# A change to a kernel

A Trainium2 kernel in raw Bass. Each change is traced through the code before it is run; then its result is given, and at the end why.

## The inputs

The reference program's inputs, by name, type and shape:

~~~text
x: float32 [12500, 16]
src: int32 [412500]
dst: int32 [412500]
edge_attr_8: float32 [412500, 8]
edge_weight: float32 [412500]
node_vec1: float32 [12500, 1]
L0_gnn_W_msg_tp: float32 [16, 8, 16]
L0_gnn_W_msg_lin: float32 [16, 16]
L0_gnn_W_upd_tp: float32 [16, 16, 16]
L0_gnn_W_upd_lin: float32 [16, 16]
L1_gnn_weight_matrix: float32 [8, 16, 16]
L1_gnn_bias: float32 [16]
L2_gnn_node_enc_w0: float32 [16, 64]
L2_gnn_node_enc_b0: float32 [64]
L2_gnn_node_enc_w1: float32 [64, 64]
L2_gnn_node_enc_b1: float32 [64]
L2_gnn_node_enc_g: float32 [64]
L2_gnn_node_enc_beta: float32 [64]
L2_gnn_edge_enc_w0: float32 [8, 64]
L2_gnn_edge_enc_b0: float32 [64]
L2_gnn_edge_enc_w1: float32 [64, 64]
L2_gnn_edge_enc_b1: float32 [64]
L2_gnn_edge_enc_g: float32 [64]
L2_gnn_edge_enc_beta: float32 [64]
L2_gnn_edge_blk_w0: float32 [2, 192, 64]
L2_gnn_edge_blk_b0: float32 [2, 64]
L2_gnn_edge_blk_w1: float32 [2, 64, 64]
L2_gnn_edge_blk_b1: float32 [2, 64]
L2_gnn_edge_blk_g: float32 [2, 64]
L2_gnn_edge_blk_beta: float32 [2, 64]
L2_gnn_node_blk_w0: float32 [2, 128, 64]
L2_gnn_node_blk_b0: float32 [2, 64]
L2_gnn_node_blk_w1: float32 [2, 64, 64]
L2_gnn_node_blk_b1: float32 [2, 64]
L2_gnn_node_blk_g: float32 [2, 64]
L2_gnn_node_blk_beta: float32 [2, 64]
L2_gnn_dec_w0: float32 [64, 64]
L2_gnn_dec_b0: float32 [64]
L2_gnn_dec_w1: float32 [64, 16]
L2_gnn_dec_b1: float32 [16]
L3_gnn_W1: float32 [32, 16]
L3_gnn_b1: float32 [32]
L3_gnn_W2: float32 [16, 32]
L3_gnn_b2: float32 [16]
~~~

## The kernel

This version passes the check below. Parts that the changes do not touch are left out, as marked.

~~~python
from contextlib import ExitStack
import numpy as np
import concourse.bass as bass
from concourse import mybir
F32 = mybir.dt.float32
BF16 = mybir.dt.bfloat16
I32 = mybir.dt.int32
FP8 = mybir.dt.float8e4
ALU = mybir.AluOpType
ACT = mybir.ActivationFunctionType
AX = mybir.AxisListType
N = 12500
E = 412500
P = 125
WIN = 64
S = 6
# ... lines 17 to 23 left out
LANES = 128
BLOCK_T = 30
BLOCK = P * BLOCK_T
BLOCKS = E // BLOCK
SPAN = 3
CELLS = 35
OWN, SPILL = 33, 34
# ... lines 31 to 42 left out
        self.sem, self.base, self.steps = sem, base, list(steps)
        assert len(set(self.steps)) == len(self.steps), self.steps
        self.n = len(self.steps)
    def at(self, step, i):
        return i * self.n + (self.base + self.steps.index(step) + 1)
# ... lines 48 to 77 left out
def _gnn(nc, ctx, ins, out):
    def sb(name, shape, dt=F32, at=None):
        return (at or ctx).enter_context(nc.sbuf_tensor(name, shape, dt))
    def sem(name):
        return ctx.enter_context(nc.semaphore(name))
# ... lines 83 to 126 left out
    earlier = sb("earlier", [P, P])
    ident128 = sb("ident128", [LANES, LANES])
    iota128 = sb("iota128", [LANES, LANES])
# ... lines 130 to 175 left out
    with ExitStack() as st:
# ... lines 177 to 318 left out
        def _(pool):
# ... lines 320 to 339 left out
            pool.tensor_copy(iota128[:, :], iota128_i[:, :]).then_inc(consts, 1)
# ... lines 341 to 355 left out
            pool.tensor_scalar(ramp128[:, :], iota128[:, :], lane[:, 0:1], None, ALU.subtract).then_inc(consts, 1)
# ... lines 357 to 467 left out
    edge_block = dict(src=ins["src"].rearrange("(k p t) -> k p t", p=P, t=BLOCK_T),
                      dst=ins["dst"].rearrange("(k p t) -> k p t", p=P, t=BLOCK_T),
                      weight=ins["edge_weight"].rearrange("(k p t) -> k p t", p=P, t=BLOCK_T),
                      attr=ins["edge_attr_8"].rearrange("(k p t) a -> k p (t a)", p=P, t=BLOCK_T))
# ... lines 472 to 477 left out
    TURNS = [(t, min(t + 4, BLOCK_T)) for t in range(0, BLOCK_T, 4)]
    HOTS = [(0, 9), (9, 18), (18, 27), (27, CELLS)]
# ... lines 480 to 484 left out
    def sorted_message(name, table, agg_src, agg_dst, agg_spill):
        with ExitStack() as st:
# ... lines 487 to 506 left out
            bv = Chain(sem(f"{name}_sum_v"), 0, ["upper", "top", "diagonal", "above", "lower", "shift", "last", "high",
                                                 "middle", "low"]
                       + [f"hot{g}" for g in range(len(HOTS))] + ["same", "repeats", "repeated", "to_spare", "if_repeated", "spill_at", "spill_from"])
            bt = Chain(sem(f"{name}_sum_t"), 0, ["rows"] + [f"added{g}" for g in range(len(HOTS))] + ["merged"])
            bs = Chain(sem(f"{name}_sum_s"), 0, ["weights", "gaps", "attrs", "rows_out"]
                       + [f"{w}{g}" for g in range(len(HOTS)) for w in ("away", "ready", "target")] + ["merged_out"])
            added, sooner_made = sem(f"{name}_added"), sem(f"{name}_sooner_made")
# ... lines 514 to 517 left out
            srcE, dstE = tiles("src", [P, BLOCK_T], I32), tiles("dst", [P, BLOCK_T], I32)
            wE, attrE = tiles("wt", [P, BLOCK_T]), tiles("attr", [P, BLOCK_T * A])
            firstA = tiles("first", [LANES, 1], I32)
            window = tiles("window", [LANES, AF])
            own, low, gap, to_own = (tile(x, [P, BLOCK_T]) for x in ("own", "low", "gap", "to_own"))
            blk = tile("blk", [P, BLOCK_T], I32)
            cell, within, rank, slot = (tile(x, [P, BLOCK_T]) for x in ("cell", "within", "rank", "slot"))
            source = tiles("source", [P, BLOCK_T])
            dlo, low_row, place_ = tiles("dlo", [P, BLOCK_T]), tiles("low_row", [P, BLOCK_T]), tiles("place", [P, BLOCK_T])
            targets_ = tiles("targets", [LANES, SLOTS // 2], BF16)
            away, ready_ = tile("away", [LANES, 9, LANES]), tile("ready", [LANES, 1])
            across = tile("across", [P, BLOCK_T])
            hot_c = tile("hot_c", [P, BLOCK_T, SPILL], BF16)
            picked = tile("picked", [P, BLOCK_T, SPILL])
            lates, lates16 = tile("lates", [P, 1]), tile("lates16", [P, 1], BF16)
            spill_rank, spill_gap = tile("spill_rank", [P, BLOCK_T]), tile("spill_gap", [P, BLOCK_T])
            sooner = tile("sooner", [P, BLOCK_T, BLOCK_T])
            hot_d = tile("hot_d", [P, BLOCK_T, LANES], BF16)
            turned = tiles("turned", [LANES, BLOCK_T, P])
            pair = tile("pair", [P, BLOCK_T, BLOCK_T])
            prod = tile("prod", [P, BLOCK_T, F, A])
            summed = tile("summed", [P, BLOCK_T, F])
            rec = tiles("rec", [P, BLOCK_T, REC])
            index = tiles("index", [P, BLOCK_T], I32)
            base_, most, over, dump = (tile(x, [P, 1]) for x in ("base", "most", "over", "dump"))
            late = tile("late", [P, BLOCK_T])
            empty = tile("empty", [LANES, CELLS, REC])
            slots = tiles("slots", [LANES, CELLS, REC])
            back = tiles("back", [LANES, 1])
            shift = tiles("shift", [LANES, LANES])
            upper, top, lower = (tile(x, [LANES, CELLS]) for x in ("upper", "top", "lower"))
            hot = tile("hot", [LANES, CELLS, LANES])
            thirds = tile("thirds", [LANES, CELLS, SPAN, F])
            diagonal, same, repeats = (tile(x, [LANES, LANES]) for x in ("diagonal", "same", "repeats"))
            repeated, aside = tile("repeated", [LANES, 1]), tile("aside", [LANES, 1])
            spill_at = tiles("spill_at", [LANES, 1], I32)
            merged = tiles("merged", [LANES, 2 * F])
            lists = tiles("lists", [LANES, LISTS])
            rows_t = tiles("rows_t", [CELLS, 2 * LANES], BF16)
            blank = tile("blank", [1, 512])
            total = tile("total", [LANES, CHUNKS * F])
            far = tile("far", [1, 1])
            acc = [st.enter_context(nc.psum_tensor(f"{name}_acc{b}", [LANES, 512], F32)) for b in range(4)]
            ps_y = [st.enter_context(nc.psum_tensor(f"{name}_y{b}", [LANES, 512], F32)) for b in range(2)]
            ps_turn = st.enter_context(nc.psum_tensor(f"{name}_turn", [LANES, 512], F32))
# ... lines 563 to 568 stand in the diff
            def attrs_of(k, x):
                return per_parity(k, x, 48, 0)
            def writes_of(k, x):
                return per_parity(k, x, 16 * BLOCK_T, 0)
            def slots_of(k, x):
                return per_parity(k, x, 32, 0)
            def inside(k):
                return not isinstance(k, int) or k < BLOCKS
            LAST = f"prod{len(TURNS) - 1}"
            block = st.enter_context(nc.Block())
            @block.sync
            def _(sp):
                sp.wait_ge(ready, 2)
                def ends_(k, x, before):
                    u = bass.ds(k, 1)
                    if before >= 2:
                        sp.wait_ge(av.sem, av.end(k - 2))
                        sp.sem_inc(sp_tick, 1)
                    sp.dma_start(srcE[x][:, :], edge_block["src"][u].squeeze(0)).then_inc(ends_in[x], 16)
                    sp.dma_start(dstE[x][:, :], edge_block["dst"][u].squeeze(0)).then_inc(ends_in[x], 16)
                    sp.dma_start(firstA[x][:, :], dst_block[u, 0:1].broadcast_to([LANES, 1])).then_inc(ends_in[x], 16)
                def attrs_(k, x, before):
                    u = bass.ds(k, 1)
                    if before >= 2:
                        sp.wait_ge(cv.sem, cv.at(LAST, k - 2))
                        sp.sem_inc(sp_tick, 1)
                        sp.wait_ge(cs.sem, cs.at("attrs", k - 2))
                        sp.sem_inc(sp_tick, 1)
                    sp.dma_start(wE[x][:, :], edge_block["weight"][u].squeeze(0)).then_inc(attrs_in[x], 16)
                    sp.dma_start(attrE[x][:, :], edge_block["attr"][u].squeeze(0)).then_inc(attrs_in[x], 16)
                    at = first_target(sp, u)
                    sp.dma_start(window[x][:, :], table[bass.ds(at, LANES), :]).then_inc(attrs_in[x], 16)
                    sp.dma_start(records_k[u].squeeze(0), empty[:, :, :].rearrange("p c f -> p (c f)")).then_inc(filled[x], 16)
                def slots_(k, x, before):
                    b = bass.ds(k, 1)
                    sp.wait_ge(written[x], writes_of(k, x))
                    sp.sem_inc(sp_tick, 1)
                    if before >= 2:
                        sp.wait_ge(bt.sem, bt.end(k - 2))
                        sp.sem_inc(sp_tick, 1)
                        sp.wait_ge(bv.sem, bv.end(k - 2))
                        sp.sem_inc(sp_tick, 1)
                        sp.wait_ge(bs.sem, bs.at(f"target{len(HOTS) - 1}", k - 2))
# ... lines 612 to 614 left out
                def store(k, x, before):
# ... lines 616 to 618 left out
                    sp.wait_ge(bv.sem, bv.at("spill_from", k))
# ... lines 620 to 629 left out
                    sp.wait_ge(bs.sem, bs.at(f"target{len(HOTS) - 1}", k))
# ... lines 631 to 646 left out
            def _(pool):
                def body(k, x, before):
# ... lines 649 to 654 left out
                    for t in range(BLOCK_T):
# ... lines 656 to 660 left out
                def spill(k, x, before):
                    pool.wait_ge(bv.sem, bv.at("spill_at", k))
# ... lines 663 to 665 left out
                    if before:
                        pool.wait_ge(added, k * 16)
                        pool.sem_inc(pool_tick, 1)
                    pool.indirect_dma_start(
                        agg_spill, bass.IndirectOffsetOnAxis(ap=spill_at[x][:, 0:1], axis=0), merged[x][:, F:2 * F],
                        None, compute_op=ALU.add).then_inc(added, 16)
                pool.memset(sooner[:, :, :], 1.0).then_inc(sooner_made, 1)
                pool.wait_ge(sooner_made, 1)
                pool.affine_select(out=sooner[:, :, :], in_=sooner[:, :, :], compare_op=ALU.is_gt, fill=0.0,
                                   base=0, pattern=[[1, BLOCK_T], [-1, BLOCK_T]], channel_multiplier=0).then_inc(sooner_made, 1)
                in_pairs(pool, BLOCKS, 0, body)
                for k in (BLOCKS - 2, BLOCKS - 1):
                    spill(k, k % 2, k)
                pool.wait_ge(added, 16 * BLOCKS)
            @block.vector
            def _(dve):
                def place(k, x, before):
                    src_, dst_ = srcE[x][:, :], dstE[x][:, :]
                    dve.wait_ge(ends_in[x], ends_of(k, x))
                    if before:
                        dve.wait_ge(av.sem, av.end(k - 1))
                    if before >= 2:
                        dve.wait_ge(cs.sem, cs.at("source", k - 2))
                        dve.wait_ge(cv.sem, cv.at("index", k - 2))
                    dve.tensor_tensor(dlo[x][:, :], dst_, firstA[x][0:P, :].broadcast_to([P, BLOCK_T]), ALU.subtract).then_inc(av.sem, 1)
                    dve.tensor_copy(source[x][:, :], src_).then_inc(av.sem, 1)
                    dve.tensor_tensor(own[:, :], src_, dst_, ALU.is_equal).then_inc(av.sem, 1)
                    dve.tensor_scalar(blk[:, :], src_, 7, None, ALU.logical_shift_right).then_inc(av.sem, 1)
                    dve.wait_ge(av.sem, av.at("chunk", k))
                    dve.tensor_scalar(blk[:, :], blk[:, :], 171.0, None, ALU.mult).then_inc(av.sem, 1)
                    dve.wait_ge(av.sem, av.at("scaled", k))
                    dve.tensor_scalar(blk[:, :], blk[:, :], 9, None, ALU.logical_shift_right).then_inc(av.sem, 1)
                    dve.wait_ge(av.sem, av.at("block", k))
                    dve.scalar_tensor_tensor(out=low[:, :], in0=blk[:, :], scalar=float(-SPAN * LANES), in1=src_, op0=ALU.mult, op1=ALU.add).then_inc(av.sem, 1)
                    dve.tensor_scalar(to_own[:, :], blk[:, :], -1.0, float(OWN), ALU.mult, ALU.add).then_inc(av.sem, 1)
                    dve.wait_ge(av.sem, av.at("low", k))
                    dve.tensor_tensor(gap[:, :], dlo[x][:, :], low[:, :], ALU.subtract).then_inc(av.sem, 1)
                    dve.wait_ge(av.sem, av.at("to_own", k))
                    dve.tensor_tensor(to_own[:, :], to_own[:, :], own[:, :], ALU.mult).then_inc(av.sem, 1)
                    dve.wait_ge(av.sem, av.at("own_gap", k))
                    dve.tensor_tensor(gap[:, :], gap[:, :], own[:, :], ALU.mult).then_inc(av.sem, 1)
                    dve.wait_ge(av.sem, av.at("if_own", k))
                    dve.tensor_tensor(cell[:, :], to_own[:, :], blk[:, :], ALU.add).then_inc(av.sem, 1)
# ... lines 709 to 721 stand in the diff
                    dve.tensor_tensor(pair[:, :, :], pair[:, :, :], sooner[:, :, :], ALU.mult).then_inc(av.sem, 1)
                    dve.wait_ge(av.sem, av.at("masked", k))
                    dve.tensor_reduce(within[:, :], pair[:, :, :], axis=AX.X, op=ALU.add).then_inc(av.sem, 1)
                    dve.wait_ge(at_.sem, at_.at("count", k))
                    dve.tensor_tensor(picked[:, :, :], hot_c[:, :, :], ps_count.unsqueeze(1).broadcast_to([P, BLOCK_T, SPILL]),
                                      ALU.mult).then_inc(av.sem, 1)
                    dve.wait_ge(av.sem, av.at("picked", k))
                    dve.tensor_reduce(across[:, :], picked[:, :, :], axis=AX.X, op=ALU.add).then_inc(av.sem, 1)
                    dve.wait_ge(av.sem, av.at("across", k))
                    dve.tensor_tensor(rank[:, :], across[:, :], within[:, :], ALU.add).then_inc(av.sem, 1)
                    dve.wait_ge(av.sem, av.at("rank", k))
                    dve.tensor_scalar(late[:, :], rank[:, :], float(LANES), None, ALU.is_ge).then_inc(av.sem, 1)
                    dve.wait_ge(av.sem, av.at("late", k))
                    dve.tensor_reduce(lates[:, :], late[:, :], axis=AX.X, op=ALU.add).then_inc(av.sem, 1)
                    dve.wait_ge(av.sem, av.at("lates", k))
                    dve.tensor_copy(lates16[:, :], lates[:, :]).then_inc(av.sem, 1)
                    dve.scalar_tensor_tensor(out=slot[:, :], in0=rank[:, :], scalar=float(CELLS), in1=cell[:, :],
                                             op0=ALU.mult, op1=ALU.add).then_inc(av.sem, 1)
                    dve.tensor_tensor(pair[:, :, :], late[:, :].unsqueeze(1).broadcast_to([P, BLOCK_T, BLOCK_T]), sooner[:, :, :],
                                      ALU.mult).then_inc(av.sem, 1)
                    dve.wait_ge(av.sem, av.at("sooner", k))
                    dve.tensor_reduce(within[:, :], pair[:, :, :], axis=AX.X, op=ALU.add).then_inc(av.sem, 1)
                    dve.wait_ge(av.sem, av.at("sooner_sum", k))
                    dve.wait_ge(at_.sem, at_.at("spills", k))
                    dve.tensor_tensor(spill_rank[:, :], within[:, :], ps_lates.broadcast_to([P, BLOCK_T]), ALU.add).then_inc(av.sem, 1)
                    dve.wait_ge(av.sem, av.at("spill_rank", k))
                    dve.tensor_scalar(spill_gap[:, :], spill_rank[:, :], float(CELLS), float(SPILL), ALU.mult, ALU.add).then_inc(av.sem, 1)
                    dve.wait_ge(av.sem, av.at("spill_slot", k))
                    dve.tensor_tensor(spill_gap[:, :], spill_gap[:, :], slot[:, :], ALU.subtract).then_inc(av.sem, 1)
                    dve.wait_ge(av.sem, av.at("spill_gap", k))
                    dve.tensor_tensor(spill_gap[:, :], spill_gap[:, :], late[:, :], ALU.mult).then_inc(av.sem, 1)
                    dve.wait_ge(av.sem, av.at("if_late", k))
                    dve.scalar_tensor_tensor(out=slot[:, :], in0=spill_gap[:, :], scalar=base_[:, :], in1=slot[:, :],
                                             op0=ALU.add, op1=ALU.add).then_inc(av.sem, 1)
                    dve.tensor_tensor(spill_rank[:, :], spill_rank[:, :], late[:, :], ALU.mult).then_inc(av.sem, 1)
                    dve.wait_ge(av.sem, av.at("late_rank", k))
                    dve.tensor_reduce(most[:, :], spill_rank[:, :], axis=AX.X, op=ALU.max).then_inc(av.sem, 1)
                    dve.wait_ge(av.sem, av.at("most", k))
                    dve.tensor_tensor(over[:, :], over[:, :], most[:, :], ALU.max).then_inc(av.sem, 1)
                    dve.tensor_scalar(late[:, :], spill_rank[:, :], float(LANES), None, ALU.is_ge).then_inc(av.sem, 1)
                    dve.tensor_scalar(rank[:, :], slot[:, :], -1.0, dump[:, :], ALU.mult, ALU.add).then_inc(av.sem, 1)
                    dve.wait_ge(av.sem, av.at("to_spare", k))
                    dve.tensor_tensor(rank[:, :], rank[:, :], late[:, :], ALU.mult).then_inc(av.sem, 1)
                    dve.wait_ge(av.sem, av.at("if_too_late", k))
                    dve.tensor_tensor(place_[x][:, :], rank[:, :], slot[:, :], ALU.add).then_inc(av.sem, 1)
                    dve.tensor_scalar(base_[:, :], base_[:, :], float(SLOTS), None, ALU.add).then_inc(av.sem, 1)
                def message(k, x, before):
                    if before >= 2:
                        dve.wait_ge(written[x], writes_of(k - 2, x))
                    dve.wait_ge(av.sem, av.at("place", k))
                    dve.tensor_copy(index[x][:, :], place_[x][:, :]).then_inc(cv.sem, 1)
                    dve.wait_ge(attrs_in[x], attrs_of(k, x))
                    for j, (t, e) in enumerate(TURNS):
                        dve.wait_ge(ct.sem, ct.at(f"gathered{j}", k))
                        if before and j == 0:
                            dve.wait_ge(cv.sem, cv.end(k - 1))
                        dve.tensor_tensor(prod[:, t:e], ps_y[j % 2][0:P, 0:(e - t) * AF].rearrange("p (t f a) -> p t f a", f=F, a=A),
                                          attrE[x][:, t * A:e * A].rearrange("p (t a) -> p t a", a=A).unsqueeze(2)
                                          .broadcast_to([P, e - t, F, A]), ALU.mult).then_inc(cv.sem, 1)
                    dve.wait_ge(cv.sem, cv.at(LAST, k))
                    if before:
                        dve.wait_ge(cs.sem, cs.at("silu", k - 1))
                    dve.tensor_reduce(summed[:, :, :], prod[:, :, :, :], axis=AX.X, op=ALU.add).then_inc(cv.sem, 1)
                def sum_(k, x, before):
                    s = slots[x]
                    dve.wait_ge(slots_in[x], slots_of(k, x))
                    if before:
                        dve.wait_ge(bv.sem, bv.end(k - 1))
                        dve.wait_ge(bt.sem, bt.at("merged", k - 1))
                    dve.tensor_scalar(upper[:, :], s[:, :, 0], 0.0, None, ALU.is_ge).then_inc(bv.sem, 1)
                    dve.tensor_scalar(top[:, :], s[:, :, 0], float(LANES), None, ALU.is_ge).then_inc(bv.sem, 1)
                    dve.tensor_scalar(diagonal[:, :], ident128[:, :], s[:, SPILL, 27:28], None, ALU.mult).then_inc(bv.sem, 1)
                    dve.wait_ge(bv.sem, bv.at("top", k))
                    dve.scalar_tensor_tensor(out=lower[:, :], in0=upper[:, :], scalar=-1.0, in1=top[:, :], op0=ALU.add, op1=ALU.add).then_inc(bv.sem, 1)
                    dve.wait_ge(bv.sem, bv.at("above", k))
                    dve.scalar_tensor_tensor(out=lower[:, :], in0=lower[:, :], scalar=float(-LANES), in1=s[:, :, 0],
                                             op0=ALU.mult, op1=ALU.add).then_inc(bv.sem, 1)
                    dve.tensor_scalar(shift[x][:, :], ramp128[:, :], back[x][:, :], None, ALU.is_equal).then_inc(bv.sem, 1)
                    message_ = s[:, :, 11:11 + F]
                    dve.tensor_tensor(thirds[:, :, 2, :], message_, bc3(top[:, :], [LANES, CELLS, F]), ALU.mult).then_inc(bv.sem, 1)
                    dve.tensor_tensor(thirds[:, :, 1, :], message_, bc3(upper[:, :], [LANES, CELLS, F]), ALU.mult).then_inc(bv.sem, 1)
                    dve.wait_ge(bv.sem, bv.at("high", k))
                    dve.tensor_tensor(thirds[:, :, 0, :], message_, thirds[:, :, 1, :], ALU.subtract).then_inc(bv.sem, 1)
                    dve.wait_ge(bv.sem, bv.at("middle", k))
                    dve.tensor_tensor(thirds[:, :, 1, :], thirds[:, :, 1, :], thirds[:, :, 2, :], ALU.subtract).then_inc(bv.sem, 1)
                    if before >= 2:
# ... lines 808 to 814 stand in the diff
                    dve.wait_ge(bv.sem, bv.at("same", k))
                    dve.tensor_tensor(repeats[:, :], same[:, :], earlier128[:, :], ALU.mult).then_inc(bv.sem, 1)
                    dve.wait_ge(bv.sem, bv.at("repeats", k))
                    dve.tensor_reduce(repeated[:, :], repeats[:, :], axis=AX.X, op=ALU.max).then_inc(bv.sem, 1)
                    dve.tensor_tensor(aside[:, :], spare128[:, :], s[:, SPILL, 27:28], ALU.subtract).then_inc(bv.sem, 1)
                    dve.wait_ge(bv.sem, bv.at("to_spare", k))
                    dve.tensor_tensor(aside[:, :], aside[:, :], repeated[:, :], ALU.mult).then_inc(bv.sem, 1)
                    dve.wait_ge(bv.sem, bv.at("if_repeated", k))
                    if before >= 2:
                        dve.wait_ge(added, k * 16 - 16)
                    dve.tensor_tensor(spill_at[x][:, :], aside[:, :], s[:, SPILL, 27:28], ALU.add).then_inc(bv.sem, 1)
                    dve.tensor_copy(lists[x][:, LIST_SRC:LIST_SRC + 1].bitcast(I32), s[:, SPILL, 27:28]).then_inc(bv.sem, 1)
                dve.wait_ge(sooner_made, 2)
                dve.memset(empty[:, :, :], 0.0).then_inc(flushed, 1)
                dve.wait_ge(flushed, 1)
                dve.memset(empty[:, :, 0:1], float(-1 - LANES)).then_inc(ready, 1)
                dve.memset(empty[:, :, 1:2], -1.0).then_inc(ready, 1)
                dve.memset(base_[:, :], 0.0).then_inc(flushed, 1)
                dve.memset(over[:, :], 0.0).then_inc(flushed, 1)
                for x in range(2):
                    dve.memset(rec[x][:, :, :], 0.0).then_inc(flushed, 1)
# ... lines 836 to 841 stand in the diff
                        place(k, x, before)
                    if before >= 1 and (not isinstance(k, int) or k - 1 < BLOCKS):
                        message(k - 1, y, before - 1)
                    if before >= 3:
                        sum_(k - 3, y, before - 3)
                in_pairs(dve, BLOCKS, 3, body)
                dve.wait_ge(flushed, 9)
                dve.tensor_reduce(far[:, :], ps_misc[0:1, 256:256 + P], axis=AX.X, op=ALU.max).then_inc(flushed, 1)
                dve.wait_ge(flushed, 10)
                dve.tensor_scalar(far[:, :], far[:, :], float(LANES), None, ALU.is_ge).then_inc(flushed, 1)
                dve.wait_ge(flushed, 11)
                dve.tensor_tensor(disorder[:, :], disorder[:, :], far[:, :], ALU.max).then_inc(flushed, 1)
                dve.wait_ge(flushed, 12)
            @block.scalar
            def _(act):
                def place(k, x, before):
                    if before >= 2:
                        act.wait_ge(ct.sem, ct.end(k - 2))
                    for j, (t, e) in enumerate(TURNS):
                        act.wait_ge(at_.sem, at_.at(f"turned{j}", k))
                        act.activation(turned[x][:, t:e, :].rearrange("p t q -> p (t q)"), ps_turn[:, 0:(e - t) * P], ACT.Copy).then_inc(as_.sem, 1)
                def message(k, x, before):
                    act.wait_ge(attrs_in[x], attrs_of(k, x))
                    act.wait_ge(av.sem, av.at("row", k))
                    if before >= 2:
                        act.wait_ge(written[x], writes_of(k - 2, x))
                    act.activation(rec[x][:, :, 0], low_row[x][:, :], ACT.Copy).then_inc(cs.sem, 1)
                    act.activation(rec[x][:, :, 1], dlo[x][:, :], ACT.Copy).then_inc(cs.sem, 1)
                    act.activation(rec[x][:, :, 27], source[x][:, :], ACT.Copy).then_inc(cs.sem, 1)
                    act.activation(rec[x][:, :, 2], wE[x][:, :], ACT.Copy).then_inc(cs.sem, 1)
                    act.activation(rec[x][:, :, 3:3 + A], attrE[x][:, :].rearrange("p (t a) -> p t a", a=A), ACT.Copy).then_inc(cs.sem, 1)
                    act.wait_ge(cv.sem, cv.at("summed", k))
                    act.activation(rec[x][:, :, 11:11 + F], summed[:, :, :], ACT.Silu,
                                   scale=float(1 / np.float32(np.sqrt(F * A)))).then_inc(cs.sem, 1)
                def sum_(k, x, before):
                    act.wait_ge(slots_in[x], slots_of(k, x))
                    if before >= 2:
                        act.wait_ge(lists_out[x], per_parity(k, x, 48, -48))
                    act.activation(lists[x][:, LIST_W:LIST_W + CELLS], slots[x][:, :, 2], ACT.Copy).then_inc(bs.sem, 1)
                    act.activation(lists[x][:, LIST_DLO:LIST_DLO + CELLS], slots[x][:, :, 1], ACT.Copy).then_inc(bs.sem, 1)
                    act.activation(lists[x][:, LIST_ATTR:LISTS].rearrange("p (c a) -> p c a", a=A), slots[x][:, :, 3:3 + A], ACT.Copy).then_inc(bs.sem, 1)
                    act.wait_ge(bt.sem, bt.at("rows", k))
                    act.activation(rows_t[x][:, :], ps_rows, ACT.Copy).then_inc(bs.sem, 1)
                    for g, (c, e) in enumerate(HOTS):
# ... lines 886 to 889 left out
                        for n in range(c, e):
                            last = act.activation(away[:, n - c, :], iota128[:, :], ACT.Square, scale=-1.0, bias=slots[x][:, n, 1:2])
# ... lines 892 to 896 left out
                    act.wait_ge(bt.sem, bt.at("merged", k))
                    if before >= 2:
                        act.wait_ge(sums_out, k * 16 - 16)
                        act.wait_ge(added, k * 16 - 16)
# ... lines 901 to 911 left out
                act.wait_ge(bt.sem, bt.end(BLOCKS - 1))
                for b in range(4):
                    act.activation(total[:, b * ACC * SPAN * F:min(CHUNKS, (b + 1) * ACC * SPAN) * F],
                                   acc[b][:, 0:(min(CHUNKS, (b + 1) * ACC * SPAN) - b * ACC * SPAN) * F], ACT.Copy).then_inc(sums_flushed, 1)
# ... lines 916 to 920 left out
            def _(pe):
                def place(k, x, before):
# ... lines 923 to 925 left out
                    for t in range(BLOCK_T):
                        mm = pe.matmul(ps_count, earlier16[:, :], hot_c[:, t, :], start=t == 0, stop=t == BLOCK_T - 1)
# ... lines 928 to 934 left out
                        for n in range(t, e):
                            mm = pe.matmul(ps_turn[:, (n - t) * P:(n - t + 1) * P], hot_d[:, n, :], ident16[:, :], start=True, stop=True)
                        mm.then_inc(at_.sem, 1)
                    pe.wait_ge(av.sem, av.at("lates16", k))
                    pe.matmul(ps_lates, earlier16[:, :], lates16[:, :], start=True, stop=True).then_inc(at_.sem, 1)
                def message(k, x, before):
                    pe.wait_ge(attrs_in[x], attrs_of(k, x))
                    pe.wait_ge(as_.sem, as_.end(k))
                    for j, (t, e) in enumerate(TURNS):
                        if j >= 2:
                            pe.wait_ge(cv.sem, cv.at(f"prod{j - 2}", k))
                        elif before:
                            pe.wait_ge(cv.sem, cv.at(f"prod{len(TURNS) - 2 + j}", k - 1))
                        for n in range(t, e):
                            mm = pe.matmul(ps_y[j % 2][0:P, (n - t) * AF:(n - t + 1) * AF], turned[x][:, n, :], window[x][:, :],
                                           start=True, stop=True)
                        mm.then_inc(ct.sem, 1)
                def last_of_places(k):
                    return isinstance(k, int) and k + 3 >= BLOCKS
                def sum_(k, x, before, last):
                    if before:
                        pe.wait_ge(bs.sem, bs.end(k - 1))
                        pe.wait_ge(bv.sem, bv.end(k - 1))
                    if not last_of_places(k):
                        pe.wait_ge(as_.sem, as_.end(k + 3))
                        pe.wait_ge(av.sem, av.at("spill_rank", k + 3))
                    pe.wait_ge(bv.sem, bv.at("diagonal", k))
                    for r in range(2):
                        pe.matmul(ps_rows[:, r * LANES:(r + 1) * LANES], slots[x][:, :, r], ident128[:, :], start=True, stop=True)
                    pe.matmul(ps_source, ones128[:, :], diagonal[:, :], start=True, stop=True).then_inc(bt.sem, 1)
                    for g, (c0, e) in enumerate(HOTS):
                        pe.wait_ge(bv.sem, bv.at(f"hot{g}", k))
                        for c in range(c0, min(e, OWN)):
                            mm = pe.matmul(acc[c // ACC][:, c % ACC * SPAN * F:(c % ACC + 1) * SPAN * F], hot[:, c, :],
                                           thirds[:, c, :, :].rearrange("p h f -> p (h f)"), start=False,
                                           stop=last and (c % ACC == ACC - 1 or c == OWN - 1), skip_group_check=True)
                        mm.then_inc(bt.sem, 1)
                    mm = pe.matmul(ps_sum, hot[:, OWN, :], thirds[:, OWN, 0, :], start=True, stop=not before)
                    if before:
                        mm = pe.matmul(ps_sum, shift[x][:, :], merged[1 - x][:, 0:F], start=False, stop=True)
                    pe.wait_ge(bv.sem, bv.at("same", k))
# ... lines 976 to 982 stand in the diff
                        place(k, x, before)
                    if before >= 1 and (not isinstance(k, int) or k - 1 < BLOCKS):
                        message(k - 1, y, before - 1)
                    if before >= 3:
                        sum_(k - 3, y, before - 3, isinstance(k, int) and k == BLOCKS + 2)
                in_pairs(pe, BLOCKS, 3, body)
                pe.wait_ge(av.sem, av.at("over", BLOCKS - 1))
                pe.wait_ge(bs.sem, bs.end(BLOCKS - 1))
                pe.matmul(ps_misc[0:1, 256:256 + P], over[:, :], ident[:, :], start=True, stop=True).then_inc(flushed, 2)
        return flush_done
    def sorted_gcn(st, name, table, agg, again):
        n_loads = 4
        PICKED = OWN + 1
        GROUPS = [(0, 9), (9, 18), (18, 27), (27, PICKED)]
        G_LAST = len(GROUPS) - 1
        OWN_AT = (OWN - GROUPS[G_LAST][0]) * 3 * F
        def chain(signal, steps):
            return Chain(signal, again * len(steps) * BLOCKS, steps)
        loaded_ = [shared(f"gcn_loaded{x}") for x in range(2)]
        hot_in = [shared(f"gcn_hot_in{x}") for x in range(2)]
        spilled = [shared(f"gcn_spilled{x}") for x in range(2)]
        table_in, sums_out, flushed = shared(f"gcn_table_in"), shared(f"gcn_sums_out"), shared(f"gcn_flushed")
        v = chain(shared(f"gcn_pick_v"), [f"pick{h}" for h in range(SPAN)] + ["pick_own"])
        sh = chain(shared("gcn_shift_v"), ["shift"])
        s = chain(shared(f"gcn_values_v"), [f"summed{g}" for g in range(len(GROUPS))] + ["values_own", "values", "values_spill", "rest0", "rest1"])
        u = chain(shared(f"gcn_merge_v"), ["merged_out"])
        t = chain(shared(f"gcn_gather_t"), [f"gathered{g}" for g in range(len(GROUPS))])
        m = chain(shared(f"gcn_merge_t"), ["merged"])
        a = chain(shared(f"gcn_keep_s"), ["kept", "window"])
        o = chain(shared(f"gcn_split_s"), ["part0", "part1"])
        def tile(k, shape, dt=F32):
            return sb(f"{name}_s_{k}", shape, dt, st)
        def tiles(k, shape, dt=F32):
            return [tile(f"{k}{x}", shape, dt) for x in range(2)]
        whole, parts = tile("whole", [LANES, CHUNKS, F]), tile("parts", [LANES, CHUNKS, 3, F], BF16)
        rows_ = tiles("rows", [LANES, PICKED * LANES], BF16)
        lists_ = tiles("lists", [LANES, LIST_SRC + 1])
        back = tiles("back", [LANES, 1])
        window, window_in = tiles("window", [LANES, F]), tiles("window_in", [LANES, F])
        pick = tiles("pick", [LANES, SPAN, OWN * LANES], BF16)
        pick_own = tiles("pick_own", [LANES, LANES])
# ... lines 1024 to 1077 left out
        def vector(dve):
# ... lines 1079 to 1090 left out
            def pick_(k, x, h):
                dve.tensor_scalar(pick[x][:, h, :], rows_[x][:, 0:OWN * LANES], lane_below[:, h:h + 1], None, ALU.is_equal).then_inc(v.sem, 1)
            def pick_rest(k, x):
                dve.tensor_scalar(pick_own[x][:, :], rows_[x][:, OWN * LANES:PICKED * LANES], lane_below[:, 0:1], None, ALU.is_equal).then_inc(v.sem, 1)
            def shifts(k, x, before):
                if before >= 2:
                    dve.wait_ge(m.sem, m.end(k - 2))
                dve.tensor_scalar(shift[x][:, :], ramp128[:, :], back[x][:, :], None, ALU.is_equal).then_inc(sh.sem, 1)
            def scale(k, x, before):
# ... lines 1100 to 1113 left out
                dve.tensor_tensor(values[:, SPILL, :], spill[x][:, :], kept[x][:, SPILL:CELLS].broadcast_to([LANES, F]), ALU.mult).then_inc(s.sem, 1)
# ... lines 1115 to 1171 left out
        def tensor(pe):
# ... lines 1173 to 1188 left out
            def scatter(k, x, before):
# ... lines 1190 to 1194 left out
                pe.matmul(ps_sum[:, 3 * F:4 * F], shift[x][:, :], merged[1 - x][:, :], start=True, stop=False, skip_group_check=True)
                for c in range(CELLS):
                    mm = pe.matmul(ps_sum[:, 0:3 * F], hot[x][:, c * LANES // 2:(c + 1) * LANES // 2].bitcast(FP8),
                                   split[x][:, c, :, :].rearrange("p r f -> p (r f)"), start=False, stop=c == CELLS - 1,
                                   skip_group_check=True)
# ... lines 1200 to 1219 left out
    def sorted_conv(st, name, table, agg):
# ... lines 1221 to 1311 left out
        def vector(dve):
# ... lines 1313 to 1324 left out
            def pick_(k, x, h):
                dve.tensor_scalar(pick[x][:, h, :], rows_[x][:, 0:OWN * LANES], lane_below[:, h:h + 1], None, ALU.is_equal).then_inc(v.sem, 1)
            def pick_rest(k, x):
                dve.tensor_scalar(pick_own[x][:, :], rows_[x][:, OWN * LANES:PICKED * LANES], lane_below[:, 0:1], None, ALU.is_equal).then_inc(v.sem, 1)
            def shifts(k, x, before):
                if before >= 2:
                    dve.wait_ge(m.sem, m.end(k - 2))
                dve.tensor_scalar(shift[x][:, :], ramp128[:, :], back[x][:, :], None, ALU.is_equal).then_inc(sh.sem, 1)
            def products(k, x, before):
# ... lines 1334 to 1351 left out
                dve.tensor_tensor(product[x][:, SPILL], spill[x][:, :].unsqueeze(1).broadcast_to([LANES, A, F]),
                                  bc3(attr_[:, SPILL, :], [LANES, A, F]), ALU.mult).then_inc(s.sem, 1)
# ... lines 1354 to 1414 left out
        def tensor(pe):
# ... lines 1416 to 1431 left out
            def scatter(k, x, before):
# ... lines 1433 to 1445 left out
                pe.matmul(ps_sum[:, 0:F + 1], shift[x][:, :], merged[1 - x][:, :], start=True, stop=False, skip_group_check=True)
                for c in range(CELLS):
                    pe.matmul(ps_sum[:, F + 1:F + 4], hot[x][:, c * LANES // 2:(c + 1) * LANES // 2].bitcast(FP8),
                              weights_[x][:, c, :], start=False, stop=False, skip_group_check=True)
                pe.wait_ge(o.sem, o.end(k))
                pe.matmul(ps_sum[:, 0:F], spread[:, :], w_conv_rows[:, :], start=False, stop=True, skip_group_check=True).then_inc(m.sem, 1)
# ... lines 1452 to 1475 left out
    def sorted_mlp(st, name, rnd):
# ... lines 1477 to 1555 left out
        def ps(k, n=1):
            return [st.enter_context(nc.psum_tensor(f"{name}_s_ps_{k}{x}", [LANES, 512], F32)) for x in range(n)]
# ... lines 1558 to 1661 left out
        def vector(dve):
# ... lines 1663 to 1681 left out
            def picks(k, x, s, before):
# ... lines 1683 to 1690 left out
                for h in range(SPAN):
                    dve.tensor_scalar(pick[p][:, h, 0:(f - c) * LANES], rows_[:, c * LANES:f * LANES], lane_below[:, h:h + 1], None, ALU.is_equal).then_inc(vp.sem, 1)
                dve.tensor_scalar(to_hot[p][:, 0:(e - c) * LANES], to_rows[:, c * LANES:e * LANES], lane[:, 0:1], None, ALU.is_equal).then_inc(vp.sem, 1)
# ... lines 1694 to 1749 left out
            def shifts(k, x, before):
# ... lines 1751 to 1753 left out
                dve.tensor_scalar(shift[:, :], ramp128[:, :], back[x][:, :], None, ALU.is_equal).then_inc(vs.sem, 1)
# ... lines 1755 to 1770 left out
                    dve.wait_ge(vm.sem, vm.at("both", k))
# ... lines 1772 to 1774 left out
                    dve.wait_ge(vm.sem, vm.at("both", k))
# ... lines 1776 to 1948 left out
        def tensor(pe):
# ... lines 1950 to 1995 left out
            def gather(k, x, s, before):
# ... lines 1997 to 2003 left out
                for c in range(c0, e):
# ... lines 2005 to 2013 left out
                    for r in range(3):
                        mm = pe.matmul(to_, to_hot[p][:, here], window[:, r, 1, :], start=c == SPILL and r == 0, stop=r == 2)
                mm.then_inc(tg.sem, 1)
            def hidden1(k, x, s, before):
# ... lines 2018 to 2026 left out
                for j in pairs(s):
                    f = min((j + 1) * 2 * D, width(s)) - j * 2 * D
                    pe.matmul(ps_h1[p % NB][0:f, j * LANES:(j + 1) * LANES], g_sb[p][:, j * 2 * D:j * 2 * D + f], ident128[:, :], start=j == 0,
                              stop=False, is_transpose=True, skip_group_check=True)
                if enc:
                    mm = pe.matmul(ps_h1[p % NB][:, 0:n_], W["eblk_e0"][:, :], first_t[p][:, 0:n_], start=False, stop=True, skip_group_check=True)
                else:
                    mm = pe.matmul(ps_h1[p % NB][:, 0:n_], W["eblk_e1"][:, :], states[p][:, 0:n_], start=False, stop=True, skip_group_check=True)
# ... lines 2035 to 2045 left out
            def part_sums(k, x, s, before):
                c0, e = PARTS5[s]
                pe.wait_ge(z2.sem, z2.at(f"{s}", k))
                if s == 0:
# ... lines 2050 to 2053 left out
                    pe.matmul(ps_sum[:, CARRY:CARRY + D], shift[:, :], merged[1 - x][:, :], start=True, stop=False, skip_group_check=True)
                else:
                    pe.matmul(ps_sum[:, CARRY + D:CARRY + D + 1], zeros16[:, :], zeros16[:, 0:1], start=False, stop=False, skip_group_check=True)
                for c in range(c0, e):
                    mm = pe.matmul(ps_sum[:, 0:3 * D + 1], hot[x][:, c * LANES // 2:(c + 1) * LANES // 2].bitcast(FP8), split[s][:, c - c0, 0:3 * D + 1],
                                   start=False, stop=c == CELLS - 1, skip_group_check=True)
                mm.then_inc(ts.sem, 2 if s == NG - 1 else 1)
            def sums(k, x, s, before):
# ... lines 2062 to 2066 left out
                for c in range(c0, e):
                    mm = pe.matmul(ps_sum[:, 0:2 * D if enc else D], wide[s][:, (c - c0) * LANES:(c - c0 + 1) * LANES], units_of(x, c),
                                   start=c == 0, stop=False, skip_group_check=True)
                mm.then_inc(ts.sem, 1)
            def carry(k, x, before):
                pe.wait_ge(vs.sem, vs.end(k))
                pe.matmul(ps_sum[:, 3 * D:4 * D], shift[:, :], merged[1 - x][:, :], start=False, stop=False, skip_group_check=True)
                for c in range(CELLS):
                    mm = pe.matmul(ps_sum[:, 2 * D:2 * D + 1], hot[x][:, c * LANES // 2:(c + 1) * LANES // 2].bitcast(FP8), ones_lane16[:, :],
                                   start=False, stop=c == CELLS - 1, skip_group_check=True)
# ... lines 2077 to 2136 left out
    def edge_pass(name, tables, target, width, agg, kind, rnd=0):
# ... lines 2138 to 2166 left out
        with ExitStack() as st:
# ... lines 2168 to 2191 left out
            def ps(k):
                return st.enter_context(nc.psum_tensor(f"{name}_ps_{k}", [2 * D, 512], F32))
# ... lines 2194 to 2316 left out
            def _(dve):
                def targets(i, h, first):
# ... lines 2319 to 2325 left out
                    dve.tensor_tensor(same[h][:, :, :], bc3(Jt[:, :], [P, S, P]),
                                      B[h][:, :].rearrange("p (q s) -> p s q", s=S), ALU.is_equal).then_inc(q.sem, 1)
# ... lines 2328 to 3038 left out
~~~

## The check

Each version is built for the chip and then run in the instruction-level simulator with its race detector on. The run must end, and the outputs must be finite and agree with the reference within bounds. A version can fail by a data race, a semaphore race, a deadlock, NaN or inf, wrong values, a read of memory that it has not written, or a refusal by the build. The simulator fills memory that was never written with NaN and refuses most reads of bytes that still belong to an earlier tile. The race detector takes semaphore waits and drains, with what follows from them, as order. Queue order serves between TensorE's matmuls and transposes, except in the row-tile case below; on another engine it does not order a compute instruction's write after an earlier compute instruction's read, whatever the distance. It also counts as data races, when nothing orders them, two engines on one PSUM bank and 32-partition quadrant, reads included; two matmuls from different row tiles of one tiling mode into one bank and quadrant; and two Pool instructions in which different Q7 cores both read or both write the same 16 partitions, the cores being counted from each operand's start partition. A wait on an engine's compute instruction covers its earlier compute instructions. Most reads of SBUF or PSUM bytes last written under another tensor's name are refused, padding included.

## Change 1, to the kernel above

~~~diff
--- before.py
+++ after.py
@@ -563,6 +563,8 @@
             ps_misc = st.enter_context(nc.psum_tensor(f"{name}_misc", [LANES, 512], F32))
             ps_count, ps_lates = ps_misc[0:P, 0:SPILL], ps_misc[0:P, 40:41]
             ps_sum, ps_spill, ps_both = ps_misc[:, 64:64 + F], ps_misc[:, 64 + F:64 + 2 * F], ps_misc[:, 64:64 + 2 * F]
+            ps_iota = acc[3][:, 256:256 + LANES]
+            blanked, iota_placed = sem(f"{name}_blanked"), sem(f"{name}_iota_placed")
             ps_rows, ps_source = ps_turn[0:CELLS, 0:2 * LANES], ps_turn[:, 2 * LANES:3 * LANES]
             def ends_of(k, x):
                 return per_parity(k, x, 48, 0)
@@ -709,13 +711,15 @@
                     dve.wait_ge(av.sem, av.at("own_part", k))
                     dve.scalar_tensor_tensor(out=low_row[x][:, :], in0=gap[:, :], scalar=float(-LANES), in1=low[:, :], op0=ALU.add, op1=ALU.add).then_inc(av.sem, 1)
                     dve.wait_ge(av.sem, av.at("cell", k))
+                    if before >= 4:
+                        dve.wait_ge(bt.sem, bt.at(f"added{len(HOTS) - 1}", k - 4))
                     dve.tensor_tensor(hot_c[:, :, :], bc3(cell[:, :], [P, BLOCK_T, SPILL]),
-                                      iota128[0:P, 0:SPILL].unsqueeze(1).broadcast_to([P, BLOCK_T, SPILL]), ALU.is_equal).then_inc(av.sem, 1)
+                                      ps_iota[0:P, 0:SPILL].unsqueeze(1).broadcast_to([P, BLOCK_T, SPILL]), ALU.is_equal).then_inc(av.sem, 1)
                     if before:
                         dve.wait_ge(at_.sem, at_.end(k - 1))
                     for t, e in TURNS:
                         dve.tensor_tensor(hot_d[:, t:e, :], bc3(dlo[x][:, t:e], [P, e - t, LANES]),
-                                          iota128[0:P, :].unsqueeze(1).broadcast_to([P, e - t, LANES]), ALU.is_equal).then_inc(av.sem, 1)
+                                          ps_iota[0:P, :].unsqueeze(1).broadcast_to([P, e - t, LANES]), ALU.is_equal).then_inc(av.sem, 1)
                     dve.tensor_tensor(pair[:, :, :], bc3(cell[:, :], [P, BLOCK_T, BLOCK_T]),
                                       cell[:, :].unsqueeze(1).broadcast_to([P, BLOCK_T, BLOCK_T]), ALU.is_equal).then_inc(av.sem, 1)
                     dve.wait_ge(av.sem, av.at("pair", k))
@@ -808,7 +812,7 @@
                         dve.wait_ge(lists_out[x], per_parity(k, x, 48, -48))
                     for g, (c, e) in enumerate(HOTS):
                         dve.tensor_tensor(hot[:, c:e, :], bc3(lower[:, c:e], [LANES, e - c, LANES]),
-                                          iota128[:, :].unsqueeze(1).broadcast_to([LANES, e - c, LANES]), ALU.is_equal).then_inc(bv.sem, 1)
+                                          ps_iota.unsqueeze(1).broadcast_to([LANES, e - c, LANES]), ALU.is_equal).then_inc(bv.sem, 1)
                     dve.wait_ge(bt.sem, bt.at("rows", k))
                     dve.wait_ge(bs.sem, bs.at("rows_out", k))
                     dve.tensor_scalar(same[:, :], ps_source, s[:, SPILL, 27:28], None, ALU.is_equal).then_inc(bv.sem, 1)
@@ -836,6 +840,9 @@
                 dve.memset(blank[:, :], 0.0).then_inc(flushed, 1)
                 dve.tensor_scalar(dump[:, :], spare[:, :], float(BLOCKS * SLOTS - N), None, ALU.add).then_inc(flushed, 1)
                 dve.wait_ge(flushed, 7)
+                dve.wait_ge(blanked, 1)
+                dve.tensor_copy(ps_iota, iota128[:, :]).then_inc(iota_placed, 1)
+                dve.wait_ge(iota_placed, 1)
                 def body(k, x, before):
                     y = 1 - x
                     if inside(k):
@@ -976,7 +983,8 @@
                     pe.matmul(ps_spill, same[:, :], slots[x][:, SPILL, 11:11 + F], start=True, stop=True).then_inc(bt.sem, 1)
                 pe.wait_ge(flushed, 7)
                 for b in range(4):
-                    pe.matmul(acc[b][:, :], blank[:, 0:LANES], blank[:, :], start=True, stop=False, skip_group_check=True)
+                    mm = pe.matmul(acc[b][:, :], blank[:, 0:LANES], blank[:, :], start=True, stop=False, skip_group_check=True)
+                mm.then_inc(blanked, 1)
                 def body(k, x, before):
                     y = 1 - x
                     if inside(k):
~~~

### Trace

1. The diff, hunk by hunk.
 - Hunk 1: `ps_iota = acc[3][:, 256:256 + LANES]`, a view of columns 256 to 383 of bank `acc3`; new semaphores `blanked` and `iota_placed`.
 - Hunk 2: in DVE `place`, a wait on `added3` of block k-4 when `before >= 4`; `hot_c` and the eight `hot_d` pieces read `ps_iota`.
 - Hunk 3: in DVE `sum_`, the four `hot` pieces read `ps_iota`.
 - Hunk 4: DVE waits `blanked` 1, copies `iota128` to `ps_iota`, and waits `iota_placed` 1.
 - Hunk 5: the last of the four PE blanking matmuls increments `blanked`.

2. Which columns of `acc3` does the accumulation use? `rec` puts the message at `11:11 + F` and the source at 27, so F = 16 and one cell takes SPAN * F = 48 columns. `ACC` is defined in left-out lines. Four banks must hold 33 cells, so it is at least 9, and a 512-column bank holds at most 10. With 10, `acc3` holds cells 30, 31, 32 at columns 0 to 143, and 256 to 383 are free. With 9 it would hold cells 27 to 32 at 0 to 287, which would overlap. The filled bank, 512 // 48 = 10, is the natural reading, but the constant is not printed. The final ACT copy from bank 3 reads `(min(CHUNKS, 120) - 90) * 16` columns under 10, at most 144 if CHUNKS is at most 99, so it does not reach the iota.

3. Who writes the bytes first? `flushed` reaches 7 through the first `empty` memset, `base_`, `over`, two `rec`, `blank` and `dump`. PE waits 7 and issues four matmuls over all 512 columns; the last increments `blanked`. PE matmuls complete in order, so 1 covers the bank-3 matmul. DVE waits for it, then writes fp32 [128, 128] into PSUM, a legal 4-byte write. `iota_placed` 1 is awaited before any read. The circle closes: DVE's seven increments all precede its wait for `blanked`, and PE needs nothing else in between. The source `iota128` comes from Pool under `consts`; no DVE wait on `consts` is printed, yet its consumers at this stage read the same tensor before the change.

4. Can a later matmul destroy the iota? Bank 3 gets one `start=True`, before the copy. All later matmuls there have `start=False` and name only cell columns. As the Trainium skill's PSUM page says, a matmul without the first flag adds where the bit is set on the columns it writes, and VectorE writes leave the bits alone. The blanking set the bits on columns 0 to 143, so sums still add; columns 256 to 383 are not addressed again.

5. Are the operands legal? Each changed `tensor_tensor` has one SBUF input and one PSUM input, both at partition 0. Only two PSUM tensor inputs would be a fault. `hot_c` and `hot_d` are bf16 outputs in SBUF, so the narrow-write rule for PSUM does not arise. The shapes match the removed slices: [0:125, 0:34], [0:125, 128], [128, 128]. Values 0 to 127 are exact in fp32.

6. Bank sharing is the real question: DVE reads bank 3 while PE accumulates there, and different columns still collide. PE writes bank 3 only for cells 30 to 32, inside group 3 (cells 27 to 34, cut at OWN = 33). Group 2 ends at cell 26, in bank 2. Group 3 is behind `pe.wait_ge(bv.sem, bv.at("hot3", k))`.
 - k = 0 to 2: no `sum_` runs; the only accesses are the DVE reads.
 - DVE trip 3: `place(3)` reads, `message(2)`, then `sum_(0)` reads in `hot0` to `hot3`. PE writes bank 3 for block 0 only after `hot3` of 0, which covers earlier DVE instructions, `place(3)` included.
 - DVE trip 4: `before` = 4, so `place(4)` first waits `added3` of 0, signalled by the last matmul of group 3. Its reads come after those writes.
 - Middle, k = 50: `place(50)` waits `added3` of 46; PE next writes bank 3 for block 47 after `hot3` of 47, issued by DVE after `place(50)`.

7. Does the `hot` read in `sum_` have its own cover in the tail? BLOCKS = 412500 / 3750 = 110. Trips 110, 111 and 112 run no `place`, so the new wait is absent there. `sum_(107)`, however, begins with `dve.wait_ge(bt.sem, bt.at("merged", k - 1))`, and `merged` follows `added3` in chain `bt`. So `sum_(107)` to `sum_(109)` read after the earlier block's bank-3 writes.

8. Does the condition `before >= 4` hold inside the rolled loop? `in_pairs` is left out. `sum_` gets `before - 3` and tests `before >= 2` for `lists_out` and `added`, so the passing code needs the outer value to reach 5 in the steady state. The new threshold is lower, so it is met there too, and k - 4 is never negative when it holds.

9. Could the new wait deadlock? `place(k)` waits for PE's group 3 of block k-4. That PE call sits in PE trip k-1 and needs `as_.end(k-1)`, `spill_rank` of k-1, `bv.end(k-5)`, `bs.end(k-5)`, and `diagonal` and `hot3` of k-4. All DVE parts are in DVE trip k-1 or earlier, before `place(k)`. ACT's `place(k-1)` needs `turned` of k-1 and `ct.end(k-3)`, also earlier work. At k = 4 this is `added3` of 0 against PE trip 3. No term needs `place(4)`, so no cycle exists.

10. The end: ACT reads the four `acc` banks after `bt.end(109)`, which follows `hot3` of 109, DVE's last read of `ps_iota`. DVE's ending reads only `ps_misc`. No collision.

11. Semaphores: `blanked` and `iota_placed` have one increment each and waits for 1. They live in `ctx`, so each call adds two to the 256 of the core; the total cannot be formed from the printed lines. No new PSUM bank is taken: 4 + 2 + 1 + 1 = 8 as before.

12. Weighing: no printed line leads to a failure. What remains is the unprinted `ACC` and the semaphore total. The riskiest new access is the DVE read of `ps_iota` in `place` against PE's cells 30 to 32; `dve.wait_ge(bt.sem, bt.at(f"added{len(HOTS) - 1}", k - 4))` closes one side, and PE's wait on `hot3` the other. The forecast is a pass.

Verdict before the run: it passes the check (chance of passing: 84 in 100).

### Result

The version passed the check. It also gave the right result on a Trainium2 chip.

## Why change 1 passed

A near version failed with a data race:

~~~text
PsumBankConflict: PSUM bank conflict (core 0): PE WRITE(e0_sort_misc) and the earlier DVE READ(e0_sort_misc) both use PSUM bank 7, partitions 0-31, and nothing orders them: the earlier instruction is DVE instruction #638 and engine PE is only synchronized with DVE instructions through #630.
Prior Instruction I-3379 : DVE TensorTensor out=[dt.bfloat16@e0_sort_hot_d_set+3584:[[3840, 125], [1, 256]]] in=[dt.float32@e0_sort_dlo0_set+28:[[30, 125], [1, 2], [0, 128]], dt.float32@e0_sort_misc_set+96:[[512, 125], [0, 2], [1, 128]]] op=AluOpType.is_equal  update:S[e0_sort_index_v]++1
[cut]
~~~

From that version to this one (the hunks that bear on the fault; one other is left out):

~~~diff
--- before.py
+++ after.py
@@ -564,6 +564,6 @@
             ps_count, ps_lates = ps_misc[0:P, 0:SPILL], ps_misc[0:P, 40:41]
             ps_sum, ps_spill, ps_both = ps_misc[:, 64:64 + F], ps_misc[:, 64 + F:64 + 2 * F], ps_misc[:, 64:64 + 2 * F]
-            ps_iota = ps_misc[:, 96:96 + LANES]
-            iota_placed = sem(f"{name}_iota_placed")
+            ps_iota = acc[3][:, 256:256 + LANES]
+            blanked, iota_placed = sem(f"{name}_blanked"), sem(f"{name}_iota_placed")
             ps_rows, ps_source = ps_turn[0:CELLS, 0:2 * LANES], ps_turn[:, 2 * LANES:3 * LANES]
             def ends_of(k, x):
@@ -712,4 +712,6 @@
                     dve.scalar_tensor_tensor(out=low_row[x][:, :], in0=gap[:, :], scalar=float(-LANES), in1=low[:, :], op0=ALU.add, op1=ALU.add).then_inc(av.sem, 1)
                     dve.wait_ge(av.sem, av.at("cell", k))
+                    if before >= 4:
+                        dve.wait_ge(bt.sem, bt.at(f"added{len(HOTS) - 1}", k - 4))
                     dve.tensor_tensor(hot_c[:, :, :], bc3(cell[:, :], [P, BLOCK_T, SPILL]),
                                       ps_iota[0:P, 0:SPILL].unsqueeze(1).broadcast_to([P, BLOCK_T, SPILL]), ALU.is_equal).then_inc(av.sem, 1)
@@ -841,4 +841,7 @@
                 dve.tensor_scalar(dump[:, :], spare[:, :], float(BLOCKS * SLOTS - N), None, ALU.add).then_inc(flushed, 1)
                 dve.wait_ge(flushed, 7)
+                dve.wait_ge(blanked, 1)
+                dve.tensor_copy(ps_iota, iota128[:, :]).then_inc(iota_placed, 1)
+                dve.wait_ge(iota_placed, 1)
                 def body(k, x, before):
                     y = 1 - x
@@ -981,5 +984,6 @@
                 pe.wait_ge(flushed, 7)
                 for b in range(4):
-                    pe.matmul(acc[b][:, :], blank[:, 0:LANES], blank[:, :], start=True, stop=False, skip_group_check=True)
+                    mm = pe.matmul(acc[b][:, :], blank[:, 0:LANES], blank[:, :], start=True, stop=False, skip_group_check=True)
+                mm.then_inc(blanked, 1)
                 def body(k, x, before):
                     y = 1 - x
~~~

The easiest place to break is DVE reading `ps_iota` while PE writes the same bank. Disjoint columns do not help: the check and the Trainium skill's PSUM page both count by bank and 32-partition quadrant.

The near version kept the iota in `ps_misc[:, 96:96 + LANES]`. Its message names bank 7 and the read that fills `hot_d` from offset 3584 = 28 * 128, the eighth piece. PE was synchronized only through DVE #630, eight instructions before #638. That fits `hot_c` as #630, so the PE write is likely a `ps_count` matmul, which needs `hot_c` but not the eight `hot_d` pieces. The message does not name that matmul.

Here the iota lies in `acc[3]`, which PE writes once at blanking and then only in group 3 of each block. `dve.wait_ge(blanked, 1)` puts the copy after the blanking. `dve.wait_ge(bt.sem, bt.at(f"added{len(HOTS) - 1}", k - 4))` puts `place(k)`'s reads after block k-4's writes. The next writes, for block k-3, wait for `hot3`, which DVE issues in `sum_(k-3)` after `place(k)`. In trips 110 to 112, `sum_` waits for `merged` of the previous block. The version without the `added3` wait is not run.

The trace in hindsight. The forecast was right, and steps 6 and 7 decided it.

Step 6: "PE writes bank 3 only for cells 30 to 32" is false. The blanking matmul for b = 3 writes all 512 columns too, before the copy, as step 3 had it.

Step 10: "DVE's ending reads only `ps_misc`" is false. It also reads `far` and `disorder`, which are not in `ps_iota`'s bank.

Neither touches the outcome. Steps 2 and 4 rested on `ACC` = 10, which is not printed. Step 3 rested, for `iota128`, on the version before the change reading it at the same stage, step 8 on `in_pairs`, and step 11 left the semaphore total open. The pass settles these for this build and this check. The near message's offset 96 only repeats the literal in `ps_misc[:, 96:96 + LANES]`; it fits F = 16, which step 2 read from `rec`, but does not prove it.

To carry over. When a constant that DVE reads is moved into a PSUM bank that PE also writes, order every read against every PE write of that bank and the same 32-partition quadrant in both directions, block by block and in the tail, whatever the columns. Then check that the copy follows the bank's blanking matmul.
